# A change to a kernel

A Trainium2 kernel in Tile for eight cores. Each change is traced through the code before it is run; then its result is given, and at the end why.

## The inputs

From the reference program:

~~~python
kernel_name = 'mk_adaln_ffn_d2_seqx_r8_6ee376'
~~~

The reference program's inputs, by name, type and shape, before any split over the cores:

~~~text
x: bfloat16 [32, 128, 128]
fside_BxS_0: bfloat16 [32, 128]
cond_1024: bfloat16 [32, 128]
L0_cond_coeffs: bfloat16 [3, 3, 3]
L0_ffn_Wg: bfloat16 [128, 8]
L0_ffn_bg: bfloat16 [8]
L0_ffn_W1: bfloat16 [8, 128, 256]
L0_ffn_b1: bfloat16 [8, 256]
L0_ffn_W2: bfloat16 [8, 256, 128]
L0_ffn_b2: bfloat16 [8, 128]
L1_cond_Wx: bfloat16 [128, 128]
L1_cond_Wh: bfloat16 [128, 128]
L1_cond_b: bfloat16 [128]
L1_ffn_ln_scale: bfloat16 [128]
L1_ffn_ln_bias: bfloat16 [128]
L1_ffn_gate_w: bfloat16 [8, 128]
L1_ffn_Wg: bfloat16 [8, 128, 256]
L1_ffn_Wu: bfloat16 [8, 128, 256]
L1_ffn_Wd: bfloat16 [8, 256, 128]
L1_ffn_sWg: bfloat16 [128, 256]
L1_ffn_sWu: bfloat16 [128, 256]
L1_ffn_sWd: bfloat16 [256, 128]
~~~

## The kernel

This version passes the check below.

~~~python
import numpy as np
import ml_dtypes
from concourse import mybir
F32 = mybir.dt.float32
BF = mybir.dt.bfloat16
FP16 = mybir.dt.float16
AF = mybir.ActivationFunctionType
OP = mybir.AluOpType
AX = mybir.AxisListType
E = 8
D = 128
NB = 32
W = 2 * NB
SWEEPS = 5
POOL_E = (1, 4)
def input_shard_spec():
    b = ("core_a", "core_b", "hbm")
    return {
        "x": (b, None, None),
        "fside_BxS_0": (b, None),
        "cond_1024": (b, None),
    }
def _bc(ap, n):
    return ap.unsqueeze(len(ap.shape)).to_broadcast(list(ap.shape) + [n])
def _top2_gates(nc, pool, pre, lg, inv_t, eps, gt):
    v = nc.vector
    t3 = lambda n: pool.tile([128, 2, E], F32, name=pre + n)
    t2 = lambda n: pool.tile([128, 2], F32, name=pre + n)
    z, s2, rd = t2("z"), t2("s2"), t2("rd")
    mx, d, th, sel, den, ex, es = (t3(n) for n in "mx d th sel den ex es".split())
    for r in range(2):
        v.max(out=mx[:, r, :], in_=lg[:, r, :])
    yield
    v.tensor_tensor(d[:], lg, _bc(mx[:, :, 0], E), OP.subtract)
    nc.scalar.activation(th[:], d[:], AF.Tanh, scale=0.5 * inv_t)
    yield
    v.tensor_tensor(sel[:], lg, _bc(mx[:, :, 1], E), OP.is_ge)
    yield
    v.tensor_scalar(den[:], th[:], -1.0, 1.0, OP.mult, OP.add)
    yield
    v.reciprocal(den[:], den[:])
    yield
    v.scalar_tensor_tensor(ex[:], th[:], 1.0, den[:], OP.add, OP.mult)
    yield
    v.tensor_tensor(es[:], ex[:], sel[:], OP.mult)
    yield
    v.tensor_reduce(z[:], ex[:], AX.X, OP.add)
    v.tensor_reduce(s2[:], es[:], AX.X, OP.add)
    yield
    v.scalar_tensor_tensor(rd[:], z[:], float(eps), s2[:], OP.mult, OP.add)
    yield
    v.reciprocal(rd[:], rd[:])
    yield
    v.tensor_tensor(gt, es[:], _bc(rd[:], E), OP.mult)
    yield
def kernel(tc, ins, outs):
    nc = tc.nc
    out = outs[0]
    v, s, pe, g = nc.vector, nc.scalar, nc.tensor, nc.gpsimd
    const_np = np.zeros((128, 140), np.float32)
    const_np[:, :128] = np.eye(128)
    for n in range(4):
        for a in range(3):
            for b in range(3):
                r = n * 9 + a * 3 + b
                const_np[r, 128:132] = (a >= 1, a == 0, a == 2, a != 2)
                const_np[r, 132:136] = (b >= 1, b == 0, b == 2, b != 2)
                const_np[r, 136 + n] = 1
    const_d = nc.inline_tensor(const_np.astype(ml_dtypes.bfloat16), "constbf")
    with tc.sbuf_pool(name="const", bufs=1) as cp, tc.sbuf_pool(name="work", bufs=1) as wp, \
            tc.sbuf_pool(name="rot", bufs=3) as rp, tc.psum_pool(name="ps", bufs=1) as pp:
        def A(shape=(128, 512), dt=F32, name="pA"):
            return pp.tile(list(shape), dt, name=name, tag="A", bufs=5)
        s.preload_act_table(AF.Gelu)
        f, c = ins["fside_BxS_0"], ins["cond_1024"]
        FC = [cp.tile([36, 128], BF, name=f"FC{i}") for i in range(2)]
        nc.sync.dma_start(out=FC[1][:], in_=c[:, :].unsqueeze(1).to_broadcast([4, 9, 128]))
        CT = cp.tile([128, 140], BF, name="CT")
        nc.scalar.dma_start(out=CT[:], in_=const_d[:])
        nc.sync.dma_start(out=FC[0][:], in_=f[:, :].unsqueeze(1).to_broadcast([4, 9, 128]))
        I = CT[:, 0:128]
        mk = CT[0:36, 128:140]
        cf = cp.tile([36, 3], BF, name="cf")
        nc.gpsimd.dma_start(
            out=cf[:], in_=ins["L0_cond_coeffs"][:, :, :].rearrange("a b c -> (a b) c").unsqueeze(0).to_broadcast([4, 9, 3])
        )
        X = []
        for h in range(2):
            xt = cp.tile([128, 2, D], BF, name=f"X{h}")
            nc.scalar.dma_start(
                out=xt[:], in_=ins["x"][2 * h:2 * h + 2, :, :].flatten().rearrange("(p r d) -> p r d", p=128, r=2)
            )
            X.append(xt)
        W1 = cp.tile([128, E, 256], BF, name="W1")
        W2 = cp.tile([128, E, 2, D], BF, name="W2")
        w1v = ins["L0_ffn_W1"][:, :, :].rearrange("e d h -> d e h")
        w2v = ins["L0_ffn_W2"][:, :, :].rearrange("e (p c) d -> p e c d", c=2)
        b1r = cp.tile([8, 256], BF, name="b1r")
        b2r = cp.tile([8, D], BF, name="b2r")
        nc.sync.dma_start(out=b1r[:], in_=ins["L0_ffn_b1"][:, :])
        nc.sync.dma_start(out=W1[:, 0:4, :], in_=w1v[:, 0:4, :])
        nc.sync.dma_start(out=W2[:, 0:4], in_=w2v[:, 0:4])
        Wx = cp.tile([128, 128], BF, name="Wx")
        Wh = cp.tile([128, 128], BF, name="Wh")
        nc.sync.dma_start(out=Wx[:], in_=ins["L1_cond_Wx"][:, :])
        nc.sync.dma_start(out=Wh[:], in_=ins["L1_cond_Wh"][:, :])
        nc.sync.dma_start(out=W1[:, 4:8, :], in_=w1v[:, 4:8, :])
        nc.sync.dma_start(out=W2[:, 4:8], in_=w2v[:, 4:8])
        nc.sync.dma_start(out=b2r[:], in_=ins["L0_ffn_b2"][:, :])
        Wg0 = cp.tile([128, E], BF, name="Wg0")
        nc.gpsimd.dma_start(out=Wg0[:], in_=ins["L0_ffn_Wg"][:, :])
        dz = cp.tile([128, 512], BF, name="dz")
        v.memset(dz[:], 0.0)
        bgp = cp.tile([128, 2, E], BF, name="bgp")
        v.memset(bgp[:], 0.0)
        nc.gpsimd.dma_start(out=bgp[0:1, :, :], in_=ins["L0_ffn_bg"][:].unsqueeze(0).to_broadcast([2, E]).unsqueeze(0))
        bpad = cp.tile([128, 128], BF, name="bpad")
        v.memset(bpad[:], 0.0)
        nc.gpsimd.dma_start(out=bpad[0:1, :], in_=ins["L1_cond_b"][:].unsqueeze(0))
        hc4 = cp.tile([4, 128], BF, name="hc4")
        nc.gpsimd.dma_start(out=hc4[:], in_=c[:, :])
        Wg = cp.tile([128, 9, 256], BF, name="Wg")
        Wu = cp.tile([128, 9, 256], BF, name="Wu")
        Wd = cp.tile([128, 9, 2, D], BF, name="Wd")
        gwr = cp.tile([8, 128], BF, name="gwr")
        nc.gpsimd.dma_start(out=gwr[:], in_=ins["L1_ffn_gate_w"][:, :])
        lnr = cp.tile([2, 128], BF, name="lnr")
        nc.gpsimd.dma_start(out=lnr[0:1, :], in_=ins["L1_ffn_ln_scale"][:].unsqueeze(0))
        nc.gpsimd.dma_start(out=lnr[1:2, :], in_=ins["L1_ffn_ln_bias"][:].unsqueeze(0))
        nc.gpsimd.dma_start(out=Wg[:, 8, :], in_=ins["L1_ffn_sWg"][:, :])
        nc.gpsimd.dma_start(out=Wu[:, 8, :], in_=ins["L1_ffn_sWu"][:, :])
        nc.gpsimd.dma_start(out=Wd[:, 8], in_=ins["L1_ffn_sWd"][:, :].rearrange("(p c) d -> p c d", c=2))
        nc.gpsimd.dma_start(out=Wg[:, 0:8, :], in_=ins["L1_ffn_Wg"][:, :, :].rearrange("e d h -> d e h"))
        nc.gpsimd.dma_start(out=Wu[:, 0:8, :], in_=ins["L1_ffn_Wu"][:, :, :].rearrange("e d h -> d e h"))
        nc.gpsimd.dma_start(out=Wd[:, 0:8], in_=ins["L1_ffn_Wd"][:, :, :].rearrange("e (p c) d -> p e c d", c=2))
        e0 = cp.tile([128, 128], BF, name="e0")
        v.memset(e0[:], 0.0)
        v.memset(e0[0:1, :], 1.0)
        ones16 = cp.tile([128, 256], BF, name="ones16")
        v.memset(ones16[:], 1.0)
        one1 = cp.tile([128, 1], FP16, name="one1")
        v.memset(one1[:], 1.0)
        mh = cp.tile([128, 2], F32, name="mh")
        g.memset(mh[:], -0.5)
        m128 = cp.tile([128, 128], F32, name="m128")
        g.memset(m128[:], 1.0 / 128)
        F36 = cp.tile([36, 3, 128], BF, name="F36")
        G36 = cp.tile([36, 2, 256], BF, name="G36")
        b1T = cp.tile([128, 2, 8], F32, name="b1T")
        h0T = cp.tile([128, 4], FP16, name="h0T")
        class Half:
            pass
        a, b = Half(), Half()
        for h, z in enumerate((a, b)):
            z.h = h
            z.xT = cp.tile([128, 256], BF, name=f"xT{h}")
            z.dW = cp.tile([128, 256], BF, name=f"dW{h}")
            z.gt0 = cp.tile([128, 2, E], F32, name=f"gtA{h}")
            z.gt1 = cp.tile([128, 2, E], F32, name=f"gtB{h}")
            z.yT = cp.tile([128, 256], BF, name=f"yT{h}")
            z.xp = cp.tile([128, 256], FP16, name=f"xp{h}")
            z.H = cp.tile([128, 256], FP16, name=f"H{h}")
            z.ends = [cp.tile([128, 2, NB + 1], FP16, name=f"end{h}{i}") for i in range(2)]
            z.mine = cp.tile([128, 2, D], BF, name=f"mine{h}")
            z.pend = []
        y1 = [wp.tile([36, 128], BF, name=f"y1{i}") for i in range(2)]
        y2 = [wp.tile([36, 128], BF, name=f"y2{i}") for i in range(2)]
        def warm(n):
            wz = A(name="wz")
            for _ in range(n):
                pe.matmul(wz[:], dz[:, 0:128], dz[:], start=True, stop=True)
        def powers():
            mf = wp.tile([36, 12], F32, name="mf")
            v.tensor_copy(mf[:], mk)
            s.activation(y1[0][:], FC[0][:], AF.Identity, scale=mf[:, 0:1], bias=mf[:, 1:2])
            s.activation(y2[0][:], FC[0][:], AF.Identity, scale=mf[:, 2:3], bias=mf[:, 3:4])
            v.tensor_scalar(y1[1][:], FC[1][:], mf[:, 4:5], mf[:, 5:6], OP.mult, OP.add)
            v.tensor_scalar(y2[1][:], FC[1][:], mf[:, 6:7], mf[:, 7:8], OP.mult, OP.add)
            gtab(0)
            gtab(1)
            for i in (2, 1, 0):
                v.scalar_tensor_tensor(F36[:, i, :], y1[0][:], cf[:, i:i + 1], y2[0][:], OP.mult, OP.mult)
        def gtab(n):
            gv = G36[:, n // 2].rearrange("p (c n q) -> p n c q", c=2, n=2)[:, n % 2]
            v.scalar_tensor_tensor(gv, y1[1][:].rearrange("p (q c) -> p c q", c=2), mk[:, 8 + n:9 + n],
                                   y2[1][:].rearrange("p (q c) -> p c q", c=2), OP.mult, OP.mult)
        def transp(z):
            wps = A((128, 256), BF, name="wps")
            for r in range(2):
                pe.transpose(wps[:, r * 128:(r + 1) * 128], X[z.h][:, r, :], I)
            s.copy(z.xT[:], wps[:])
        def cond(z):
            h = z.h
            P01 = pp.tile([128, 2, 256], F32, name="P01", tag="r", bufs=2)
            P2 = A((128, 256), name="P2") if h == 0 else pp.tile([128, 512], F32, name="P2", tag="r", bufs=2)[:, 0:256]
            for i in (2, 1, 0):
                pe.matmul(P2[:] if i == 2 else P01[:, i, :], F36[:, i, :], G36[:, h, :], start=True, stop=True)
            yield
            ta = wp.tile([128, 256], F32, name=f"ta{h}")
            v.tensor_tensor(ta[:], z.xT[:], P2[:], OP.mult)
            yield
            v.tensor_tensor(ta[:], ta[:], P01[:, 1, :], OP.add)
            yield
            v.tensor_tensor(ta[:], ta[:], z.xT[:], OP.mult)
            yield
            v.tensor_tensor(z.dW[:], ta[:], P01[:, 0, :], OP.add)
            yield
        def router0(z):
            h = z.h
            lp = A((128, 2, E), name="lp")
            pe.matmul(lp[:].rearrange("p r e -> p (r e)"), e0[:], bgp[:].rearrange("p r e -> p (r e)"), start=True,
                      stop=False, skip_group_check=True)
            for r in range(2):
                pe.matmul(lp[:, r, :], z.dW[:, r * 128:(r + 1) * 128], Wg0[:], start=False, stop=r == 1,
                          skip_group_check=True)
            lg = wp.tile([128, 2, E], F32, name=f"lg{h}")
            v.tensor_copy(lg[:], lp[:])
            yield
            yield from _top2_gates(nc, wp, f"a{h}", lg[:], 1.0 / 5.0, 1e-9, z.gt0[:])
            z.gb = wp.tile([128, 2, E], BF, name=f"gb0{h}")
            v.tensor_copy(z.gb[:], z.gt0[:])
            yield
        def gates_t(z):
            gTp = A((8, 256), name="gTp")
            for r in range(2):
                pe.matmul(gTp[:, r * 128:(r + 1) * 128], z.gb[:, r, :], I, start=True, stop=True)
            z.gT = wp.tile([8, 256], BF, name=f"gT{z.h}")
            v.tensor_copy(z.gT[:], gTp[:])
        def up0(z, e):
            z.u = A((128, 2, 256), name="u")
            z.hh = rp.tile([128, 2, 256], BF, name="h0", tag="h0")
            for cc in range(2):
                pe.matmul(z.u[:, cc, :], W1[:, e, cc::2], z.dW[:], start=True, stop=True)
        def gelu0(z, e, cc):
            s.activation(z.hh[:, cc, :], z.u[:, cc, :], AF.Gelu, bias=b1T[:, cc, e:e + 1])
        def down0(z, e, hh):
            if e % 2 == 0:
                z.oe = A((128, 2, 2, D), name="oe")
            for r in range(2):
                for cc in range(2):
                    pe.matmul(z.oe[:, e % 2, r, :], hh[:, cc, r * 128:(r + 1) * 128], W2[:, e, cc, :],
                              start=cc == 0, stop=cc == 1)
        def prod0(z, e, k=None):
            if k != 1:
                z.pr = rp.tile([128, 2, 2, D], BF, name="pr", tag="pr")
            if k is None:
                gv_ = z.gt0[:, :, e:e + 2].rearrange("p r e -> p e r")
                v.tensor_tensor(z.pr[:], z.oe[:], _bc(gv_, D), OP.mult)
            else:
                v.tensor_tensor(z.pr[:, k], z.oe[:, k], _bc(z.gt0[:, :, e + k], D), OP.mult)
        def accum0(z, pr, e, ks=(0, 1)):
            for k in ks:
                for r in range(2):
                    pe.matmul(z.yp[:, r * 128:(r + 1) * 128], pr[:, k, r, :], I, start=e + k + r == 0, stop=False,
                              skip_group_check=True)
        def experts0(z):
            z.yp = pp.tile([128, 256], F32, name="yp", tag="acc", bufs=1)
            up0(z, 0)
            cur = (z.u, z.hh)
            pend, prev = {}, None
            for e in range(E):
                z.u, z.hh = cur
                gelu0(z, e, 0)
                yield
                gelu0(z, e, 1)
                if e + 1 < E:
                    up0(z, e + 1)
                    nxt = (z.u, z.hh)
                if e:
                    down0(z, e - 1, prev)
                if e == 6:
                    gates_t(z)
                if e in (5, 7):
                    accum0(z, pend.pop(e - 5), e - 5)
                if e and e % 2 == 0:
                    prod0(z, e - 2)
                    pend[e - 2] = z.pr
                prev = cur[1]
                cur = nxt
                if e == E - 1:
                    prod0(z, 6, 0)
                    pe.matmul(z.yp[:], b2r[:], z.gT[:], start=False, stop=False, skip_group_check=True)
                    xp = A((128, 256), name="xp")
                    pe.matmul(xp[:], Wx[:], z.xT[:], start=True, stop=False)
                    pe.matmul(xp[:], bpad[:], ones16[:], start=False, stop=False)
                    z.ps = sweep_bank(z, False)
                yield
            accum0(z, pend.pop(4), 4)
            down0(z, E - 1, prev)
            prod0(z, 6, 1)
            accum0(z, z.pr, 6, (0,))
            yield
            accum0(z, z.pr, 6, (1,))
            v.tensor_copy(z.yT[:], z.yp[:])
            yield
            yv = classes(z.yT)
            for ch in range(2):
                pe.matmul(z.ps[:, 2 * ch:2 * ch + 2], Wx[:], yv[:, ch], start=False, stop=False, skip_group_check=True)
            yield
            pe.matmul(xp[:], Wx[:], z.yT[:], start=False, stop=True)
            v.tensor_scalar(z.xp[:], xp[:], 60000.0, -60000.0, OP.min, OP.max)
            yield
        def classes(tile_):
            return tile_[:].rearrange("p (c n q ch) -> p ch c n q", c=2, n=2, ch=2)
        def step_bank():
            return pp.tile([128, 8, 2, NB], F32, name="step", tag="r", bufs=2)
        def sweep_bank(z, stop):
            ps = step_bank()
            xv = classes(z.xT)
            for ch in range(2):
                pe.matmul(ps[:, 2 * ch:2 * ch + 2], Wx[:], xv[:, ch], start=ch == 0, stop=False, skip_group_check=True)
            pe.matmul(ps[:, 0:4], bpad[:], ones16[:], start=False, stop=stop, skip_group_check=True)
            return ps
        def cls(ap, k):
            return ap.rearrange("p (c n q ch) -> p c ch n q", c=2, n=2, ch=2)[:, k % 2, k // 2]
        def steps(z, ps, prev, last, end):
            for k in range(4):
                if prev is not None:
                    pe.matmul(ps[:, k], Wh[:], prev, start=False, stop=True, skip_group_check=True)
                if last:
                    dst = cls(z.H[:], k)
                elif k == 3:
                    dst = end[:, :, 1:1 + NB]
                else:
                    st = rp.tile([128, 2, NB], FP16, name="st", tag=f"st{z.h}")
                    dst = st[:]
                s.activation(dst, ps[:, k], AF.Tanh)
                prev = dst
                yield
        def guess(z):
            for i in range(2):
                g.tensor_copy(z.ends[i][:, :, 0:1], h0T[:, 2 * z.h:2 * z.h + 2].unsqueeze(2))
            yield from steps(z, sweep_bank(z, True), None, False, z.ends[1])
        def rnn(z):
            for w in range(SWEEPS):
                if w == 0:
                    ps = z.ps
                else:
                    ps = step_bank()
                    xv = classes(z.xp)
                    for ch in range(2):
                        pe.matmul(ps[:, 2 * ch:2 * ch + 2], I, xv[:, ch], start=ch == 0, stop=False,
                                  skip_group_check=True)
                yield from steps(z, ps, z.ends[(w + 1) % 2][:, :, 0:NB], w == SWEEPS - 1, z.ends[w % 2])
        def consts1():
            gwp = A((128, 8), name="gwp")
            pe.matmul(gwp[:], gwr[:], I[0:8, 0:8], start=True, stop=True)
            lnp = A((128, 2), name="lnp")
            pe.matmul(lnp[:], lnr[:], I[0:2, 0:2], start=True, stop=True)
            gw = cp.tile([128, 8], F32, name="gw")
            v.tensor_copy(gw[:], gwp[:])
            ln = cp.tile([128, 2], F32, name="ln")
            v.tensor_copy(ln[:], lnp[:])
            gs = cp.tile([128, 8], F32, name="gs")
            v.tensor_scalar(gs[:], gw[:], ln[:, 0:1], None, OP.mult)
            lnb = cp.tile([128, 128], F32, name="lnb")
            v.tensor_copy(lnb[:], ln[:, 1:2].to_broadcast([128, 128]))
            yield
            mean_p = A((128, 8), name="mean_p")
            pe.matmul(mean_p[:], m128[:], gs[:], start=True, stop=True)
            cb_p = A((128, 8), name="cb_p")
            pe.matmul(cb_p[:], lnb[:], gw[:], start=True, stop=True)
            gc = cp.tile([128, 8], F32, name="gc")
            v.tensor_tensor(gc[:], gs[:], mean_p[:], OP.subtract)
            v.tensor_copy(Rt[:, 0:8], gc[:])
            v.tensor_tensor(Rt[:, 9:17], gc[:], Rt[:, 0:8], OP.subtract)
            v.memset(Rt[:, 8:9], 1.0)
            v.tensor_copy(cb[:], cb_p[:])
            yield
        Rt = cp.tile([128, 17], BF, name="Rt")
        cb = cp.tile([128, 8], F32, name="cb")
        def router1(z):
            h = z.h
            hsq = wp.tile([128, 256], FP16, name=f"hsq{h}")
            v.tensor_tensor(hsq[:], z.H[:], z.H[:], OP.mult)
            rl = A((128, 2, 10), name="rl")
            for r in range(2):
                cs = slice(r * 128, (r + 1) * 128)
                pe.matmul(rl[:, r, 0:9], z.H[:, cs], Rt[:, 0:9], start=r == 0, stop=False, skip_group_check=True)
                pe.matmul(rl[:, r, 0:8], z.H[:, cs], Rt[:, 9:17], start=False, stop=False, skip_group_check=True)
                pe.matmul(rl[:, r, 9:10], hsq[:, cs], one1[:], start=False, stop=r == 1, skip_group_check=True)
            yield
            rs = wp.tile([128, 2, 10], F32, name=f"rs{h}")
            v.tensor_copy(rs[:], rl[:])
            mu2 = wp.tile([128, 2], F32, name=f"mu2{h}")
            v.scalar_tensor_tensor(mu2[:], rs[:, :, 8], -1.0 / 16384, rs[:, :, 8], OP.mult, OP.mult)
            var = wp.tile([128, 2], F32, name=f"var{h}")
            v.scalar_tensor_tensor(var[:], rs[:, :, 9], 1.0 / 128, mu2[:], OP.mult, OP.add)
            v.tensor_scalar(var[:], var[:], 0.0, 1e-5, OP.max, OP.add)
            rstd = wp.tile([128, 2], F32, name=f"rstd{h}")
            g.tensor_tensor(rstd[:], var[:], mh[:], OP.pow)
            yield
            lg = wp.tile([128, 2, E], F32, name=f"lgb{h}")
            v.tensor_tensor(lg[:], rs[:, :, 0:8], _bc(rstd[:], E), OP.mult)
            v.tensor_tensor(lg[:], lg[:], cb[:].unsqueeze(1).to_broadcast([128, 2, E]), OP.add)
            yield
            yield from _top2_gates(nc, wp, f"b{h}", lg[:], 1.0, 1e-5, z.gt1[:])
        ORDERS = [[8] + list(range(8)), list(range(8)) + [8]]
        def g1(z, e):
            z.gp = A((128, 2, 256), name="gp")
            for cc in range(2):
                pe.matmul(z.gp[:, cc, :], Wg[:, e, cc::2], z.H[:], start=True, stop=True)
        def u1(z, e):
            z.up = A((128, 2, 256), name="up")
            for cc in range(2):
                pe.matmul(z.up[:, cc, :], Wu[:, e, cc::2], z.H[:], start=True, stop=True)
        def experts1(z, rt):
            nxt = lambda n: [next(rt, None) for _ in range(n)]
            oe, pend, ts, wait = None, [], {}, []
            ORDER = ORDERS[z.h]
            n = len(ORDER)
            def acc():
                if z.acc is None:
                    z.acc = pp.tile([128, 2, D], F32, name="acc", tag="acc", bufs=1)
                    for r in range(2):
                        pe.matmul(z.acc[:, r, :], z.yT[:, r * 128:(r + 1) * 128], I, start=r == 0, stop=False,
                                  skip_group_check=True)
                return z.acc
            def accum(last):
                p = pend.pop(0)
                accf = acc()[:].rearrange("p r d -> p (r d)")
                for k in range(2):
                    pe.matmul(accf, I, p[:, k].rearrange("p r d -> p (r d)"), start=False, stop=last and k == 1,
                              skip_group_check=True)
            def prods():
                while wait:
                    pe_, po = wait.pop(0)
                    p = rp.tile([128, 2, 2, D], BF, name="pr1", tag="pr")
                    gv_ = z.gt1[:, :, pe_ - 1:pe_ + 1].rearrange("p r e -> p e r")
                    v.tensor_tensor(p[:], po[:], _bc(gv_, D), OP.mult)
                    pend.append(p)
            def down(j):
                nonlocal oe
                e, t = ORDER[j], ts.pop(j)
                if e == 8:
                    for r in range(2):
                        for cc in range(2):
                            pe.matmul(acc()[:, r, :], t[:, cc, r * 128:(r + 1) * 128], Wd[:, e, cc, :],
                                      start=False, stop=j == n - 1 and r + cc == 2, skip_group_check=True)
                    return
                if e % 2 == 0:
                    oe = A((128, 2, 2, D), name="oe1") if z.h == 0 else \
                        pp.tile([128, 2, 2, D], F32, name="oe1", tag="r", bufs=2)
                for r in range(2):
                    for cc in range(2):
                        pe.matmul(oe[:, e % 2, r, :], t[:, cc, r * 128:(r + 1) * 128], Wd[:, e, cc, :],
                                  start=cc == 0, stop=cc == 1)
                if e % 2 == 1:
                    wait.append((e, oe))
            done = 0
            z.acc = None
            g1(z, ORDER[0])
            yield
            next(rt)
            u1(z, ORDER[0])
            yield
            for i in range(n):
                e = ORDER[i]
                gp, up = z.gp, z.up
                sg = rp.tile([128, 2, 256], BF, name="sg", tag="sg")
                ts[i] = rp.tile([128, 2, 256], BF, name="t1", tag="t1", bufs=4)
                s.activation(sg[:], gp[:], AF.Silu)
                if i + 1 < n:
                    g1(z, ORDER[i + 1])
                nxt((1, 1, 3, 3)[i] if i < 4 else 0)
                yield
                if e in POOL_E:
                    us = rp.tile([128, 2, 256], BF, name="us", tag="us")
                    s.copy(us[:], up[:])
                    g.tensor_tensor(ts[i][:], sg[:], us[:], OP.mult)
                else:
                    v.tensor_tensor(ts[i][:], sg[:], up[:], OP.mult)
                nxt((1, 1, 3, 9)[i] if i < 4 else 0)
                if len(pend) > 1:
                    accum(False)
                lag = 2 if i and ORDER[i - 1] in POOL_E else 1
                while done <= i - lag:
                    down(done)
                    done += 1
                if i >= 3:
                    prods()
                if i + 1 < n:
                    u1(z, ORDER[i + 1])
                yield
            if ORDER[-1] == 8:
                prods()
                while pend:
                    accum(False)
                down(done)
            else:
                down(done)
                prods()
                yield
                while pend:
                    accum(len(pend) == 1)
            v.tensor_tensor(z.mine[:], z.acc[:], X[z.h][:], OP.add)
            yield
        def ship(z):
            h = z.h
            every = cp.tile([128, 8, 256], BF, name=f"every{h}")
            with tc.collective(replica_groups=[list(range(8))], shared_outs=[every[:]], sems=1) as cc_:
                (recv,) = cc_.sems
                cc_.remote_dma_broadcast_einops(every[:], z.mine[:].rearrange("p r d -> p (r d)"), remote_sem=recv,
                                                repeat="R p f -> S p R f")
                cc_.wait_inc(recv, 16, acquire=[every[:]])
            ov = out[:, :, :].rearrange("(R h n) t d -> h R (n t d)", R=8, h=2)[h].rearrange("R (p f) -> p R f", p=128)
            nc.sync.dma_start(out=ov, in_=every[:])
        def step(gen, n=1):
            ok = True
            for _ in range(n):
                ok = next(gen, 0) is None
            return ok
        def drain(*gens):
            gens = list(gens)
            while gens:
                gens = [q for q in gens if step(q)]
        ET = mybir.EngineType
        with tc.manual_schedule(engines={ET.PE, ET.Activation, ET.DVE}):
            warm(8)
            powers()
            transp(a)
            gtab(2)
            b1p = A((128, 2, 8), name="b1p")
            for cc in range(2):
                pe.matmul(b1p[:, cc, :], b1r[:, cc::2], I[0:8, 0:8], start=True, stop=True)
            transp(b)
            warm(1)
            ca = cond(a)
            step(ca)
            warm(4)
            cb_ = cond(b)
            step(ca, 1)
            gtab(3)
            drain(ca)
            v.tensor_copy(b1T[:], b1p[:])
            l0a, l0b = experts0(a), experts0(b)
            rt = router0(a)
            step(l0a, 1)
            step(rt, 1)
            step(l0a, 2)
            step(cb_)
            step(rt, 3)
            step(l0a, 1)
            step(cb_)
            drain(rt)
            h0p = A((128, 4), name="h0p")
            pe.matmul(h0p[:], hc4[:], I[0:4, 0:4], start=True, stop=True)
            v.tensor_scalar(h0T[:], h0p[:], 60000.0, -60000.0, OP.min, OP.max)
            step(l0a, 2)
            step(cb_, 1)
            step(l0a, 1)
            ga, gb = guess(a), guess(b)
            while step(ga):
                step(l0a)
                step(cb_)
            drain(cb_)
            rtb = router0(b)
            cs = consts1()
            step(l0a, 4)
            step(l0b, 1)
            step(rtb, 1)
            step(l0a, 1)
            step(l0a, 1)
            step(l0b, 1)
            step(l0a, 1)
            ra, rb = rnn(a), rnn(b)
            step(ra, 1)
            drain(l0a)
            n = 0
            while step(ra):
                step(rtb, 4)
                if not step(l0b):
                    break
                n += 1
                if 3 < n < 12 and n % 2 == 0:
                    step(gb)
                if n in (9, 11):
                    step(cs)
            drain(cs)
            while step(ra):
                step(rb)
            l1a = experts1(a, router1(a))
            while step(l1a):
                if not step(rb):
                    break
            drain(rb)
            l1b = experts1(b, router1(b))
            while step(l1a):
                step(l1b)
            ship(a)
            drain(l1b)
            ship(b)
~~~

## The check

Each version is built for the chip and then run in the instruction-level simulator with its race detector on. The run must end, and the outputs must be finite and agree with the reference within bounds. A version can fail by a data race, a semaphore race, a deadlock, NaN or inf, wrong values, a read of memory that it has not written, or a refusal by the build. The simulator fills memory that was never written with NaN and refuses most reads of bytes that still belong to an earlier tile. Tile gives a tile its slot at its first write; tiles of one tag take their slots in the order in which the code first writes them, while other ready work may be reordered; a deadlock over slots is found when the kernel is built.

## Change 1, to the kernel above

~~~diff
--- before.py
+++ after.py
@@ -162,7 +162,7 @@
             z.H = cp.tile([128, 256], FP16, name=f"H{h}")
             z.ends = [cp.tile([128, 2, NB + 1], FP16, name=f"end{h}{i}") for i in range(2)]
             z.mine = cp.tile([128, 2, D], BF, name=f"mine{h}")
-            z.pend = []
+            z.oes = {}
         y1 = [wp.tile([36, 128], BF, name=f"y1{i}") for i in range(2)]
         y2 = [wp.tile([36, 128], BF, name=f"y2{i}") for i in range(2)]
         def warm(n):
@@ -236,6 +236,7 @@
         def down0(z, e, hh):
             if e % 2 == 0:
                 z.oe = A((128, 2, 2, D), name="oe")
+                z.oes[e] = z.oe
             for r in range(2):
                 for cc in range(2):
                     pe.matmul(z.oe[:, e % 2, r, :], hh[:, cc, r * 128:(r + 1) * 128], W2[:, e, cc, :],
@@ -245,7 +246,7 @@
                 z.pr = rp.tile([128, 2, 2, D], BF, name="pr", tag="pr")
             if k is None:
                 gv_ = z.gt0[:, :, e:e + 2].rearrange("p r e -> p e r")
-                v.tensor_tensor(z.pr[:], z.oe[:], _bc(gv_, D), OP.mult)
+                v.tensor_tensor(z.pr[:], z.oes[e][:], _bc(gv_, D), OP.mult)
             else:
                 v.tensor_tensor(z.pr[:, k], z.oe[:, k], _bc(z.gt0[:, :, e + k], D), OP.mult)
         def accum0(z, pr, e, ks=(0, 1)):
@@ -257,6 +258,7 @@
             z.yp = pp.tile([128, 256], F32, name="yp", tag="acc", bufs=1)
             up0(z, 0)
             cur = (z.u, z.hh)
+            yield
             pend, prev = {}, None
             for e in range(E):
                 z.u, z.hh = cur
@@ -272,9 +274,10 @@
                     gates_t(z)
                 if e in (5, 7):
                     accum0(z, pend.pop(e - 5), e - 5)
-                if e and e % 2 == 0:
-                    prod0(z, e - 2)
-                    pend[e - 2] = z.pr
+                for p in {2: (0, None), 4: (2, 0), 6: (4, 4)}.get(e, ())[z.h:z.h + 1] if e != 4 else ((2,), (0, 2))[z.h]:
+                    if p is not None:
+                        prod0(z, p)
+                        pend[p] = z.pr
                 prev = cur[1]
                 cur = nxt
                 if e == E - 1:
@@ -284,10 +287,14 @@
                     pe.matmul(xp[:], Wx[:], z.xT[:], start=True, stop=False)
                     pe.matmul(xp[:], bpad[:], ones16[:], start=False, stop=False)
                     z.ps = sweep_bank(z, False)
+                    accum0(z, pend.pop(4), 4)
+                    z.tail = (xp, prev)
                 yield
-            accum0(z, pend.pop(4), 4)
+        def tail0(z):
+            xp, prev = z.tail
             down0(z, E - 1, prev)
             prod0(z, 6, 1)
+            yield
             accum0(z, z.pr, 6, (0,))
             yield
             accum0(z, z.pr, 6, (1,))
@@ -304,8 +311,8 @@
             return tile_[:].rearrange("p (c n q ch) -> p ch c n q", c=2, n=2, ch=2)
         def step_bank():
             return pp.tile([128, 8, 2, NB], F32, name="step", tag="r", bufs=2)
-        def sweep_bank(z, stop):
-            ps = step_bank()
+        def sweep_bank(z, stop, ps=None):
+            ps = step_bank() if ps is None else ps
             xv = classes(z.xT)
             for ch in range(2):
                 pe.matmul(ps[:, 2 * ch:2 * ch + 2], Wx[:], xv[:, ch], start=ch == 0, stop=False, skip_group_check=True)
@@ -330,7 +337,7 @@
         def guess(z):
             for i in range(2):
                 g.tensor_copy(z.ends[i][:, :, 0:1], h0T[:, 2 * z.h:2 * z.h + 2].unsqueeze(2))
-            yield from steps(z, sweep_bank(z, True), None, False, z.ends[1])
+            yield from steps(z, sweep_bank(z, True, A((128, 8, 2, NB), name="gs")), None, False, z.ends[1])
         def rnn(z):
             for w in range(SWEEPS):
                 if w == 0:
@@ -535,7 +542,7 @@
             v.tensor_copy(b1T[:], b1p[:])
             l0a, l0b = experts0(a), experts0(b)
             rt = router0(a)
-            step(l0a, 1)
+            step(l0a, 2)
             step(rt, 1)
             step(l0a, 2)
             step(cb_)
@@ -558,25 +565,37 @@
             cs = consts1()
             step(l0a, 4)
             step(l0b, 1)
+            drain(l0a)
+            ta, tb = tail0(a), tail0(b)
+            ra, rb = rnn(a), rnn(b)
+            step(ta)
+            step(l0b, 1)
+            step(ta)
+            step(l0b, 1)
+            step(ta)
             step(rtb, 1)
-            step(l0a, 1)
-            step(l0a, 1)
             step(l0b, 1)
-            step(l0a, 1)
-            ra, rb = rnn(a), rnn(b)
-            step(ra, 1)
-            drain(l0a)
+            step(ta)
+            step(ra)
+            step(ta)
+            step(l0b, 1)
+            step(rtb, 1)
+            step(ra)
+            step(l0b, 1)
+            step(rtb, 1)
             n = 0
             while step(ra):
                 step(rtb, 4)
                 if not step(l0b):
                     break
                 n += 1
-                if 3 < n < 12 and n % 2 == 0:
+                if n in (2, 4, 5, 7):
                     step(gb)
-                if n in (9, 11):
+                if n in (8, 9):
                     step(cs)
             drain(cs)
+            while step(tb):
+                step(ra)
             while step(ra):
                 step(rb)
             l1a = experts1(a, router1(a))
@@ -585,8 +604,10 @@
                     break
             drain(rb)
             l1b = experts1(b, router1(b))
+            step(l1b)
             while step(l1a):
                 step(l1b)
+            step(l1b, 4)
             ship(a)
             drain(l1b)
             ship(b)
~~~

### Trace

**Step 1. The diff, hunk by hunk.**
- `z.oes = {}` replaces the unused `z.pend`; `down0` records each `oe` in it.
- `prod0` with `k is None` reads `z.oes[e]` instead of `z.oe`.
- `experts0` gains a `yield` after `up0(z, 0)`.
- The product schedule becomes a lookup by e and `z.h`.
- `accum0(z, pend.pop(4), 4)` moves into e == 7, and the rest becomes the generator `tail0`, fed by `z.tail`.
- `sweep_bank` takes an optional bank; `guess` passes a tag "A" tile (5 slots) instead of tag "r" (2 slots).
- The main step sequence is rearranged, from `l0a` through both ships.

**Step 2. Names and lookup.** For h = 0 the lookup gives e=2 → (0,), e=4 → (2,), e=6 → (4,). For h = 1 it gives e=2 → (None,), e=4 → (0, 2), e=6 → (4,). Other e give (). So `pend` holds 0, 2 and 4 in both halves before `pend.pop(e - 5)` at e = 5 and 7 and the pop of 4 at e = 7. `prev = cur[1]` runs before `z.tail = (xp, prev)`, so `prev` is expert 7's `hh`. `tail0` reads `z.oe` (pair 6), `z.pr`, `z.ps` and `z.yp`, all set by then. No removed `z.pend` has a reader.

**Step 3. Half a up to the rearranged block.** `step(l0a, 2)` now covers `up0` and gelu(0,0), as the single step did. The next steps reach gelu(3,0). `while step(ga)` gives four trips: gelu(3,1), (4,0), (4,1), (5,0). Is tag A overfull with `gs`? On the first trip the live tiles are gs, u4 and oe2, with u3's read already issued: three of five. `A((128, 8, 2, NB))` is 8·2·32·4 = 2048 bytes, exactly one bank. On the third trip oe2 goes after `prod0(2)`. This fits.

**Step 4. End of half a.** `step(l0a, 4)` emits (5,1), (6,0), (6,1), (7,0). `step(l0b, 1)` writes u0b; `drain(cb_)` has written b's `dW`. `drain(l0a)` does gelu(7,1), oe6, `prod0(6, 0)`, xp, `z.ps` in tag r, and the accumulation of 4. Live in A: u0b, oe6a, xpa. r holds only a's `ps`, since cond's r tiles were read.

Then ta1 writes the second half of oe6 and multiplies it; l0b does gelu(0,0); ta2 accumulates; l0b does (0,1) and u1b; ta3 accumulates and copies `yp` to `yT`. Does hh0b displace hh7a in the three "h0" slots? ta1's `down0(z, E - 1, prev)` is issued before hh0b's first write, so no.

ta4 adds `Wx` times the `yT` classes to `ps` before the first `step(ra)`. ta5 writes `z.xp`, while ra first needs it at its fifth step. Both orders hold.

**Step 5. Are b's gates written before its delayed products?** `router0` yields once after lg, `_top2_gates` eleven times, and once more after `gb`. Before the loop rtb takes three steps: lg, max, d/th. Loop n=1 takes sel, den, reciprocal, ex. n=2 takes es, sums, rd, reciprocal. n=3 takes gt, gb and the end. b's first `prod0` is at e = 4, in gelu(4,1). l0b has six steps before the loop, ending at gelu(2,0), so n=1 is (2,1), n=3 is (3,1), n=5 is (4,1). `gt0` is complete two trips earlier. `gates_t` reads `z.gb` at n=9.

**Step 6. Does keeping oe0b until e = 4 exhaust tag A?** Order of first writes: u2b, oe0b, u3b, gs (n=2), u4b and oe2b (n=3), u5b (n=5). At n=3, oe2b's first write finds oe0, gs and u4 live: four with itself. At u5b the live tiles are oe0, oe2 and gs, u4 having been read by gelu(4,1) just before; four again. Even if u5b had to take oe0's own slot, the DVE product that frees it needs only `down0(1)` and `gt0`, neither of which waits for u5b. No cycle over slots arises.

At n=8 consts1 adds gwp and lnp to u6 and oe4: four. At n=9 mean_p and cb_p join u7: three. At n=11 oe6 and xp remain.

**Step 7. Tag "pr", three slots.** pr6a is accumulated in ta. b writes pr0 and pr2 at e=4; pr0 is consumed at e=5, pr4 is written at e=6, pr2 is consumed at e=7 before pr6's first write. At most two or three are live.

**Step 8. Tags "acc" and "r".** b's first write of `yp` is at e = 5, n=7. a's last read of its `yp` was ta3, long before, so the only slot is free. In r, ra opens a bank at its steps 5, 9, 13, 17. At n=11 ra has made 13 steps: its w3 bank plus b's `ps` fill both slots. Could ra's step 17 open a third? n=12 makes ra 14 and l0b returns False, which breaks. Then `while step(tb): step(ra)` gives ra 15, 16 (w3 k=3, the last read of that bank), and 17 takes the freed slot. tb has five yields, so ra reaches 19; `while step(ra)` makes 20 and one rb step. `z.H` of a is complete.

tb3 and tb4 finish `yT` and `ps` for b before rb's first step, and tb5 writes `z.xp` before rb's second sweep.

**Step 9. guess b.** Steps at n = 2, 4, 5, 7 are its four yields; the last writes columns 1 to 32 of `ends[1]`. Column 0 was written by `g.tensor_copy` at n = 2. rb reads it much later. All are reached before the break at n = 12. The two cs steps at 8 and 9, plus `drain(cs)`, write `Rt` and `cb` before router1.

**Step 10. Layer 1.** rb has 19 yields left, so `while step(l1a)` breaks after 20 l1a steps, with rb exhausted and b's H written. l1a's `z.acc` takes "acc" after tb3 copied b's `yp`. The new `step(l1b)` adds gp b while a holds only oe(6,7). l1a step 21 does the last `down`, step 22 writes `mine`, each followed by an l1b step; rl, gp, up and the next gp reach four at most. b's acc is first written only after a's `mine` has read its own. b's oe1 uses r, where rb's banks have been read.

`step(l1b, 4)` brings b through i=2's first half, past Pool's e=1 product. `ship(a)` then reads `mine`, already emitted, and its wait depends on the other cores' ship of a, which needs nothing later from l1b.

**Step 11. Bank sharing.** oe6's DVE read of half 0 and PE's write of half 1 share a bank, a collision by the Trainium skill's PSUM page if unordered. They touch one tile, through `z.oe`, so the tracked dependency serialises them. `gs` has its own bank, with `start=ch == 0` clearing only it.

**Step 12. Weighing.** No fault was met. The riskiest access is b's late `prod0(0)` reading `z.oes[0]` with five A slots; `v.tensor_tensor(z.pr[:], z.oes[e][:], _bc(gv_, D), OP.mult)` at e = 4 closes it, freeing the bank with at most four tiles live. The forecast is a pass.

Verdict before the run: it passes the check (chance of passing: 88 in 100).

### Result

The version passed the check.

## Why change 1 passed

A near version read memory that it had not written, or went out of bounds:

~~~text
concourse.bass_interp.WorkerFailure: Worker process crashed during simulation: 1 (exit code 1), 2 (exit code 1), 3 (exit code 1), 4 (exit code 1), 5 (exit code 1), 6 (exit code 1), 7 (exit code 1), 8 (exit code 1)
Worker 1 raised RuntimeError: Attempt to read data for sbuf tensor gtA1_186 (id: 49) accessed memory that's uninitialized
(The other workers' errors are in this exception's `raised`, and on stderr.)
~~~

From that version to this one:

~~~diff
--- before.py
+++ after.py
@@ -163,5 +163,5 @@
             z.ends = [cp.tile([128, 2, NB + 1], FP16, name=f"end{h}{i}") for i in range(2)]
             z.mine = cp.tile([128, 2, D], BF, name=f"mine{h}")
-            z.pend = []
+            z.oes = {}
         y1 = [wp.tile([36, 128], BF, name=f"y1{i}") for i in range(2)]
         y2 = [wp.tile([36, 128], BF, name=f"y2{i}") for i in range(2)]
@@ -237,4 +237,5 @@
             if e % 2 == 0:
                 z.oe = A((128, 2, 2, D), name="oe")
+                z.oes[e] = z.oe
             for r in range(2):
                 for cc in range(2):
@@ -246,5 +247,5 @@
             if k is None:
                 gv_ = z.gt0[:, :, e:e + 2].rearrange("p r e -> p e r")
-                v.tensor_tensor(z.pr[:], z.oe[:], _bc(gv_, D), OP.mult)
+                v.tensor_tensor(z.pr[:], z.oes[e][:], _bc(gv_, D), OP.mult)
             else:
                 v.tensor_tensor(z.pr[:, k], z.oe[:, k], _bc(z.gt0[:, :, e + k], D), OP.mult)
@@ -274,7 +275,8 @@
                 if e in (5, 7):
                     accum0(z, pend.pop(e - 5), e - 5)
-                if e and e % 2 == 0:
-                    prod0(z, e - 2)
-                    pend[e - 2] = z.pr
+                for p in {2: (0, None), 4: (2, 0), 6: (4, 4)}.get(e, ())[z.h:z.h + 1] if e != 4 else ((2,), (0, 2))[z.h]:
+                    if p is not None:
+                        prod0(z, p)
+                        pend[p] = z.pr
                 prev = cur[1]
                 cur = nxt
~~~

The change advances half b's experts against its router, so the easiest thing to break is reading `z.gt0` before the router has written it. In `_top2_gates` the write is `v.tensor_tensor(gt, es[:], _bc(rd[:], E), OP.mult)`, on the twelfth step of `rtb`. Three steps precede the loop and each trip adds four, so the write comes on the third trip. `l0b` has taken six steps before the loop and reaches its e = 2 product on the first trip, when `rtb` has taken seven steps and got only as far as `ex`.

The near version still ran `prod0(z, e - 2)` at every even e above 0, so b's `prod0(0)` stood two trips ahead of the write. Its message names `gtA1`, which is b's `z.gt0`, as uninitialized.

In this version `((2,), (0, 2))[z.h]` moves b's pair 0 to e = 4, on the fifth trip. By then `z.oe` is pair 2, so `z.oes[e]` is needed to reach pair 0's bank.

In the starting kernel the same product was safe. There `l0b` reached its e = 2 product on the fourth trip, and `rtb`, with one step before the loop, had written the gates on the third. The rule comes from the code's emission order, and the message confirms it.

On a chip. No chip run of this version is shown, and a pass in the simulator leaves that open.

The trace in hindsight. Step 5 decided it: its counts (gates on trip 3, first b product on trip 5) recount correctly, and the near version's message settles that doubt. Step 6 rightly closes the price of the delay, at most four A tiles around `oe0`. Step 8 is loose: "n=12 makes ra 14" is false for `n`, which stays 11, because `if not step(l0b)` breaks on the twelfth trip before `n += 1`; the 14 steps of `ra` are right. Step 9's "before the break at n = 12" has the same slip. Neither changes an order. Step 12 names the right access but ranks its slots as the risk, when the nearer danger was the gates closed in step 5. The pass also shows that the build found no deadlock over slots; it does not confirm each count.

To carry over. When a change advances one generator in a hand-stepped schedule, count the steps of the generator that produces each operand up to the first read. If that read is then delayed, check that it still names the tile of its own iteration.
